# A change to a kernel

A Trainium2 kernel in Tile for eight cores. Each change is traced through the code before it is run; then its result is given, and at the end why.

## The inputs

From the reference program:

~~~python
kernel_name = 'mk_sandwich_d1_jaxref_r8_e04fa8'
_drawn_inputs = setup_float32
def setup_float32(seed: int=0):
    np.random.seed(seed)
    _w = jnp.asarray
    def _L0_attn_setup():
        import jax, jax.numpy as jnp
        import numpy as np
        DIM = 256
        HIDDEN = 256
        HEADS = 4
        HD = HIDDEN // HEADS
        EPS = 1e-06
        BATCH = 4
        SEQ = 256
        key = jax.random.key(0)
        k0, k1, k2, k3 = jax.random.split(key, 4)
        s = 0.02
        x = jax.random.normal(k0, (BATCH, SEQ, DIM), dtype=jnp.float32)
        W_in = jax.random.normal(k1, (HIDDEN, DIM), dtype=jnp.float32) * s
        W_gate = jax.random.normal(k2, (4 * HIDDEN, HIDDEN), dtype=jnp.float32) * s
        b_gate = jnp.zeros((4 * HIDDEN,), dtype=jnp.float32)
        rms_w = jnp.ones((HD,), dtype=jnp.float32)
        W_out = jax.random.normal(k3, (DIM, HIDDEN), dtype=jnp.float32) * s
        return {'x': x, 'W_in': W_in, 'W_gate': W_gate, 'b_gate': b_gate, 'rms_w': rms_w, 'W_out': W_out}
    _L0_attn_in = _L0_attn_setup()
    def _L0_ffn_setup():
        import jax, jax.numpy as jnp
        import numpy as np
        ALPHA = 1.702
        LIMIT = 7.0
        TOP_K = 4
        B, S, H = (1, 128, 256)
        E, D = (16, 256)
        key = jax.random.key(0)
        ks = jax.random.split(key, 7)
        s = 0.02
        return {'hidden_states': jax.random.normal(ks[0], (B, S, H), dtype=jnp.float32), 'router_weight': jax.random.normal(ks[1], (E, H), dtype=jnp.float32) * s, 'router_bias': jax.random.normal(ks[2], (E,), dtype=jnp.float32) * s, 'gate_up_proj': jax.random.normal(ks[3], (E, H, 2 * D), dtype=jnp.float32) * s, 'gate_up_proj_bias': jax.random.normal(ks[4], (E, 2 * D), dtype=jnp.float32) * s, 'down_proj': jax.random.normal(ks[5], (E, D, H), dtype=jnp.float32) * s, 'down_proj_bias': jax.random.normal(ks[6], (E, H), dtype=jnp.float32) * s}
    _L0_ffn_in = _L0_ffn_setup()
    _d = {'L0_attn_x': _L0_attn_in['x'], 'L0_attn_W_in': _L0_attn_in['W_in'], 'L0_attn_W_gate': _L0_attn_in['W_gate'], 'L0_attn_b_gate': _L0_attn_in['b_gate'], 'L0_attn_rms_w': _L0_attn_in['rms_w'], 'L0_attn_W_out': _L0_attn_in['W_out'], 'L0_ffn_router_weight': _L0_ffn_in['router_weight'], 'L0_ffn_router_bias': _L0_ffn_in['router_bias'], 'L0_ffn_gate_up_proj': _L0_ffn_in['gate_up_proj'], 'L0_ffn_gate_up_proj_bias': _L0_ffn_in['gate_up_proj_bias'], 'L0_ffn_down_proj': _L0_ffn_in['down_proj'], 'L0_ffn_down_proj_bias': _L0_ffn_in['down_proj_bias']}
    _x0 = _d['L0_attn_x']
    _d['L0_attn_x'] = jax.random.normal(jax.random.fold_in(jax.random.key(0), 1), (16, 256, 256), dtype=_x0.dtype)
    del _x0
    return _d
def setup_float32(seed=0):
    import zlib
    import numpy as np
    out = dict(_drawn_inputs(seed))
    spreads = {'L0_attn_b_gate': (0.0, 0.1), 'L0_attn_rms_w': (1.0, 0.2)}
    factors = {}
    for name, (base, spread) in spreads.items():
        noise = np.random.default_rng([zlib.crc32(name.encode()), seed]).standard_normal(out[name].shape)
        drawn = base * np.exp(spread * noise) if base else spread * noise
        out[name] = jnp.asarray(drawn.astype(out[name].dtype))
    for name, factor in factors.items():
        out[name] = (out[name] * factor).astype(out[name].dtype)
    return out
def setup_inputs():
    return {k: jnp.asarray(v).astype(jnp.bfloat16) for k, v in setup_float32(0).items()}
~~~

## The kernel

This version passes the check below. Lines that stand in the diff are not repeated here, as marked.

~~~python
from concourse import mybir, bass
from concourse.masks import make_identity
import math
dt = mybir.dt
# ... lines 5 to 13 stand in the diff
    nc = tc.nc
    V, S, G, T, D = nc.vector, nc.scalar, nc.gpsimd, nc.tensor, nc.sync
    c7 = 11.914 / (1.0 + math.exp(-11.914))
    with (
# ... lines 18 to 28 stand in the diff
        def gbank(dtype=F32, n=512):
            return pg.tile([128, n], dtype, name="gu", tag="gu")
        x_src = ins["L0_attn_x"][:].rearrange("b (p n) d -> b p n d", p=128)
# ... lines 32 to 54 stand in the diff
        V.memset(ho32[64:128, 1:2], 1.0 / 64)
        hones = cp.tile([128, 2], F32R, name="hones")
        V.tensor_copy(hones[:], ho32[:])
        on32 = cp.tile([1, 128], F32, name="on32")
# ... lines 59 to 141 stand in the diff
            gv = gub[:].rearrange("e (kd p two) -> e two kd p", kd=2, two=2)
            for gu in range(2):
# ... lines 144 to 355 stand in the diff
~~~

## The check

Each version is built for the chip and then run in the instruction-level simulator with its race detector on. The run must end, and the outputs must be finite and agree with the reference within bounds. A version can fail by a data race, a semaphore race, a deadlock, NaN or inf, wrong values, a read of memory that it has not written, or a refusal by the build. The simulator fills memory that was never written with NaN and refuses most reads of bytes that still belong to an earlier tile. Tile gives a tile its slot at its first write; tiles of one tag take their slots in the order in which the code first writes them, while other ready work may be reordered; a deadlock over slots is found when the kernel is built.

## Change 1, to the kernel above

~~~diff
--- before.py
+++ after.py
@@ -5,9 +5,10 @@
 AF = mybir.ActivationFunctionType
 OP = mybir.AluOpType
 AX = mybir.AxisListType.X
+ET = mybir.EngineType
 BF, F32, F32R = dt.bfloat16, dt.float32, dt.float32r
 E = 16
-LAG = 3
+LAG = 5
 def input_shard_spec():
     return {"L0_attn_x": (("core_a", "core_b", "hbm"), None, None)}
 def kernel(tc, ins, outs):
@@ -18,11 +19,12 @@
         tc.sbuf_pool(name="const", bufs=1) as cp,
         tc.sbuf_pool(name="wts", bufs=1) as wp,
         tc.sbuf_pool(name="act", bufs=1) as ap,
-        tc.sbuf_pool(name="moe", bufs=6) as mp,
+        tc.sbuf_pool(name="moe", bufs=8) as mp,
         tc.tile_pool(name="dram", bufs=1, space=bass.MemoryType.DRAM) as dp,
         tc.psum_pool(name="pa", bufs=3) as pa,
         tc.psum_pool(name="pg", bufs=4) as pg,
         tc.psum_pool(name="po", bufs=1) as po,
+        tc.manual_schedule(engines={ET.PE, ET.Activation, ET.DVE, ET.Pool, ET.SP}),
     ):
         def abank(dtype=F32, n=512):
             return pa.tile([128, n], dtype, name="at", tag="at")
@@ -32,23 +34,50 @@
         x_sb = [cp.tile([128, 2, 256], BF, name=f"x_sb{b}") for b in range(2)]
         D.dma_start(x_sb[0][:], x_src[0])
         win = cp.tile([128, 2, 256], BF, name="win")
-        D.dma_start(win[:], ins["L0_attn_W_in"][:].rearrange("(k p) d -> p k d", p=128))
-        wg = cp.tile([128, 4, 2, 256], BF, name="wg")
-        wg_src = ins["L0_attn_W_gate"][:].rearrange("(hp two t j) h -> hp two j t h", hp=2, two=2, t=4)
+        S.dma_start(win[:], ins["L0_attn_W_in"][:].rearrange("(k p) d -> p k d", p=128))
+        wg = [cp.tile([128, 4, 256], BF, name=f"wg{i}") for i in range(2)]
+        wg_src = ins["L0_attn_W_gate"][:].rearrange("(i r p) h -> i p r h", i=2, p=128)
+        for i in range(2):
+            D.dma_start(wg[i][:], wg_src[i])
+        wz = cp.tile([128, 512], BF, name="wz")
+        V.memset(wz[:], 0.0)
+        idf = cp.tile([128, 128], F32, name="idf")
+        make_identity(nc, idf[:])
+        small = cp.tile([9, 128], BF, name="small")
+        bg_src = ins["L0_attn_b_gate"][:].rearrange("(hp two t j) -> hp t two j", hp=2, two=2, t=4)
         for hp in range(2):
-            for two in range(2):
-                D.dma_start(wg[64 * two:64 * two + 64, :, hp, :], wg_src[hp, two])
+            G.dma_start(small[4 * hp:4 * hp + 4, :].rearrange("t (two j) -> t two j", two=2), bg_src[hp])
+        rms = ins["L0_attn_rms_w"][:].rearrange("(o j) -> o j", o=1)
+        G.dma_start(small[8:9, :].rearrange("o (two j) -> o two j", two=2), rms.unsqueeze(1).broadcast_to([1, 2, 64]))
         wout = cp.tile([128, 2, 256], BF, name="wout")
         D.dma_start(wout[:], ins["L0_attn_W_out"][:].rearrange("(k p) d -> p k d", p=128))
         D.dma_start(x_sb[1][:], x_src[1])
-        wz = cp.tile([128, 256], BF, name="wz")
-        V.memset(wz[:], 0.0)
-        idf = cp.tile([128, 128], F32, name="idf")
-        make_identity(nc, idf[:])
+        gub = cp.tile([16, 512], BF, name="gub")
+        D.dma_start(gub[:], ins["L0_ffn_gate_up_proj_bias"][:])
+        wr = cp.tile([16, 256], BF, name="wr")
+        D.dma_start(wr[:], ins["L0_ffn_router_weight"][:])
+        br = cp.tile([1, 16], BF, name="br")
+        D.dma_start(br[:], ins["L0_ffn_router_bias"][:].rearrange("(o e) -> o e", o=1))
+        db = cp.tile([16, 256], BF, name="db")
+        D.dma_start(db[:], ins["L0_ffn_down_proj_bias"][:])
+        wgu, wd = [], []
+        gu_src = ins["L0_ffn_gate_up_proj"][:].rearrange("e (k p) n -> e p k n", p=128)
+        d_src = ins["L0_ffn_down_proj"][:].rearrange("e (k p) n -> e p k n", p=128)
+        for e in range(E):
+            a = wp.tile([128, 2, 512], BF, name=f"wgu{e}")
+            D.dma_start(a[:], gu_src[e])
+            b = wp.tile([128, 2, 256], BF, name=f"wd{e}")
+            D.dma_start(b[:], d_src[e])
+            wgu.append(a)
+            wd.append(b)
+        S.preload_act_table_set("exp_and_others")
         idb = cp.tile([128, 128], BF, name="idb")
         V.tensor_copy(idb[:], idf[:])
         idr = cp.tile([128, 128], F32R, name="idr")
         V.tensor_copy(idr[:], idf[:])
+        cen = cp.tile([128, 2, 128], F32R, name="cen")
+        V.tensor_scalar(cen[:, 0, :], idf[:], -1.0 / 256, None, op0=OP.add)
+        V.tensor_scalar(cen[:, 1, :], idf[:], 0.0, -1.0 / 256, op0=OP.mult, op1=OP.add)
         ho32 = cp.tile([128, 2], F32, name="ho32")
         V.memset(ho32[:], 0.0)
         V.memset(ho32[0:64, 0:1], 1.0 / 64)
@@ -59,83 +88,67 @@
         V.memset(on32[:], 1.0)
         ones = cp.tile([1, 128], F32R, name="ones")
         V.tensor_copy(ones[:], on32[:])
+        eps6 = cp.tile([128, 1], F32, name="eps6")
+        V.memset(eps6[:], 1e-6)
         mhalf = cp.tile([128, 8], F32, name="mhalf")
         V.memset(mhalf[:], -0.5)
-        small = cp.tile([9, 128], BF, name="small")
-        bg_src = ins["L0_attn_b_gate"][:].rearrange("(hp two t j) -> hp t two j", hp=2, two=2, t=4)
-        for hp in range(2):
-            G.dma_start(small[4 * hp:4 * hp + 4, :].rearrange("t (two j) -> t two j", two=2), bg_src[hp])
-        rms = ins["L0_attn_rms_w"][:].rearrange("(o j) -> o j", o=1)
-        G.dma_start(small[8:9, 0:64], rms)
-        G.dma_start(small[8:9, 64:128], rms)
-        gub = cp.tile([16, 512], BF, name="gub")
-        G.dma_start(gub[:], ins["L0_ffn_gate_up_proj_bias"][:])
-        wr = cp.tile([16, 256], BF, name="wr")
-        G.dma_start(wr[:], ins["L0_ffn_router_weight"][:])
-        br = cp.tile([1, 16], BF, name="br")
-        G.dma_start(br[:], ins["L0_ffn_router_bias"][:].rearrange("(o e) -> o e", o=1))
-        db = cp.tile([16, 256], BF, name="db")
-        G.dma_start(db[:], ins["L0_ffn_down_proj_bias"][:])
-        wgu, wd = [], []
-        gu_src = ins["L0_ffn_gate_up_proj"][:].rearrange("e (k p) n -> e p k n", p=128)
-        d_src = ins["L0_ffn_down_proj"][:].rearrange("e (k p) n -> e p k n", p=128)
-        for e in range(E):
-            a = wp.tile([128, 2, 512], BF, name=f"wgu{e}")
-            D.dma_start(a[:], gu_src[e])
-            b = wp.tile([128, 2, 256], BF, name=f"wd{e}")
-            D.dma_start(b[:], d_src[e])
-            wgu.append(a)
-            wd.append(b)
-        def rsqrt(out, src, eps, shape, nm):
-            t = ap.tile(shape, F32, name="vt" + nm)
-            V.tensor_scalar(t[:], src, eps, None, op0=OP.add)
-            n = 1
-            for s in shape[1:]:
-                n *= s
-            G.tensor_tensor(out, t[:], mhalf[:, 0:n], op=OP.pow)
-        def stats(src_of, nm):
+        def warm(n):
+            p = gbank()
+            for i in range(n):
+                T.matmul(p[:], wz[:, 0:128], wz[:], start=True, stop=True)
+        def stats(src_of, nm, rdt=F32):
             mv = ap.tile([128, 2, 2], F32, name="mv" + nm)
-            for n in range(2):
-                st = ap.tile([128, 6], F32, name=f"st{nm}{n}")
-                V.bn_stats(st[:], src_of(n))
-                V.bn_aggr(mv[:, n, :], st[:])
-            rs = ap.tile([128, 2], F32, name="rs" + nm)
-            rsqrt(rs[:], mv[:, :, 1], 1e-5, [128, 2], nm)
+            st = [ap.tile([128, 6], F32, name=f"st{nm}{n}") for n in range(2)]
+            for n in range(2):
+                V.bn_stats(st[n][:], src_of(n))
+            for n in range(2):
+                V.bn_aggr(mv[:, n, :], st[n][:])
+            rs = ap.tile([128, 2], rdt, name="rs" + nm)
+            t = ap.tile([128, 2], F32, name="vt" + nm)
+            V.tensor_scalar(t[:], mv[:, :, 1], 1e-5, None, op0=OP.add)
+            G.tensor_tensor(rs[:], t[:], mhalf[:, 0:2], op=OP.pow)
             return mv, rs
-        p = gbank()
-        for i in range(14):
-            T.matmul(p[:, 0:256], wz[:, 0:128], wz[:], start=True, stop=True)
         winT = cp.tile([128, 2, 256], F32R, name="winT")
+        wcT = cp.tile([128, 2, 256], F32R, name="wcT")
         woutT = cp.tile([128, 2, 256], F32R, name="woutT")
-        wgT = cp.tile([128, 2, 8, 128], F32R, name="wgT")
+        wgT = cp.tile([128, 2, 4, 4, 64], F32R, name="wgT")
         sv = cp.tile([128, 9], F32, name="sv")
         svh = cp.tile([128, 9], F32, name="svh")
         wrT = cp.tile([128, 2, 16], F32R, name="wrT")
         brr = cp.tile([1, 16], F32R, name="brr")
         bgate = cp.tile([128, 2, 16], F32, name="bgate")
         bup = cp.tile([128, 2, 16], F32, name="bup")
-        def prep_win():
+        def prep_win_t():
             p = gbank(BF, 1024)
             for k in range(2):
                 for m in range(2):
                     T.transpose(p[:, (k * 2 + m) * 128:(k * 2 + m + 1) * 128], win[:, m, k * 128:(k + 1) * 128], idb[:])
-            S.activation(winT[:].rearrange("p k h -> p (k h)"), p[:, 0:512], AF.Copy)
-        def prep_wg(k):
+            V.tensor_copy(winT[:].rearrange("p k h -> p (k h)"), p[:, 0:512])
+        def prep_win_c():
+            p = gbank()
+            for kd in range(2):
+                for k in range(2):
+                    T.matmul(p[:, kd * 256:(kd + 1) * 256], cen[:, 0 if k == kd else 1, :], winT[:, k, :], start=(k == 0), stop=(k == 1))
+            V.tensor_copy(wcT[:].rearrange("p k h -> p (k h)"), p[:])
+        def prep_wg(k, eng):
             p = gbank(BF, 1024)
-            for m in range(8):
-                T.transpose(p[:, m * 128:(m + 1) * 128], wg[:, m // 2, m % 2, k * 128:(k + 1) * 128], idb[:])
-            S.activation(wgT[:, k].rearrange("p m j -> p (m j)"), p[:], AF.Copy)
+            for r in range(8):
+                T.transpose(p[:, r * 128:(r + 1) * 128], wg[r // 4][:, r % 4, k * 128:(k + 1) * 128], idb[:])
+            src = p[:].rearrange("p (q t j) -> p t q j", q=4, t=4)
+            if eng is S:
+                S.activation(wgT[:, k], src, AF.Copy)
+            else:
+                V.tensor_copy(wgT[:, k], src)
         def prep_sv():
             p = gbank(BF, 1024)
             T.transpose(p[:, 0:9], small[:], idb[0:9, 0:9])
             V.tensor_copy(sv[:], p[:, 0:9])
             V.tensor_scalar(svh[:], sv[:], 0.5, None, op0=OP.mult)
-        def prep_rest():
-            p = gbank(BF, 1024)
+        def prep_rest_pe():
+            p1 = gbank(BF, 1024)
             for k in range(2):
                 for m in range(2):
-                    T.transpose(p[:, (k * 2 + m) * 128:(k * 2 + m + 1) * 128], wout[:, m, k * 128:(k + 1) * 128], idb[:])
-            V.tensor_scalar(woutT[:].rearrange("p k h -> p (k h)"), p[:, 0:512], 0.5, None, op0=OP.mult)
+                    T.transpose(p1[:, (k * 2 + m) * 128:(k * 2 + m + 1) * 128], wout[:, m, k * 128:(k + 1) * 128], idb[:])
             p = gbank(BF, 1024)
             for k in range(2):
                 T.transpose(p[:, k * 16:(k + 1) * 16], wr[:, k * 128:(k + 1) * 128], idb[0:16, 0:16])
@@ -144,212 +157,279 @@
                 for kd in range(2):
                     o = 32 + (gu * 2 + kd) * 16
                     T.transpose(p[:, o:o + 16], gv[:, gu, kd, :], idb[0:16, 0:16])
+            return p1, p
+        def prep_rest_v(p1, p):
+            V.tensor_scalar(woutT[:].rearrange("p k h -> p (k h)"), p1[:, 0:512], 0.5, None, op0=OP.mult)
             V.tensor_copy(wrT[:].rearrange("p k e -> p (k e)"), p[:, 0:32])
             V.tensor_scalar(bgate[:].rearrange("p k e -> p (k e)"), p[:, 32:64], 1.702, None, op0=OP.mult)
             V.tensor_scalar(bup[:].rearrange("p k e -> p (k e)"), p[:, 64:96], 1.0, None, op0=OP.add)
             V.tensor_copy(brr[:], br[:])
-        x1s, zbs, scTs, sbcs = [None, None], [None, None], [None, None], [None, None]
-        def attn(b):
+        class B:
+            pass
+        bs = [B(), B()]
+        for b in range(2):
+            s = bs[b]
             t_ = f"_{b}"
-            x = x_sb[b]
-            mv1, rs1 = stats(lambda n: x[:, n, :], "1" + t_)
-            if b == 0:
-                prep_win()
-                prep_wg(0)
-                prep_wg(1)
-                prep_sv()
-            yield
-            xn = ap.tile([128, 2, 256], F32, name="xn" + t_)
-            p = abank()
-            for n in range(2):
-                V.tensor_scalar(xn[:, n, :], x[:, n, :], mv1[:, n, 0:1], rs1[:, n:n + 1], op0=OP.subtract, op1=OP.mult)
+            s.t_ = t_
+            s.x = x_sb[b]
+            s.xT = ap.tile([128, 2, 256], F32R, name="xT" + t_)
+            s.R = ap.tile([128, 256], F32, name="R" + t_)
+            s.xpT = ap.tile([128, 2, 256], F32R, name="xpT" + t_)
+            for nm in ("gf", "gi", "gc", "go", "c"):
+                setattr(s, nm, ap.tile([128, 2, 256], F32, name=nm + t_))
+            s.c2 = ap.tile([128, 2, 256], F32R, name="c2" + t_)
+            s.rx = ap.tile([128, 2, 4, 64], F32R, name="rx" + t_)
+            s.hT = ap.tile([128, 2, 256], F32R, name="hT" + t_)
+            s.x1 = ap.tile([128, 2, 256], F32, name="x1" + t_)
+            s.sh = ap.tile([128, 2], F32, name="sh" + t_)
+            s.xn = ap.tile([128, 2, 256], F32, name="xn" + t_)
+            s.zb = ap.tile([128, 2, 256], BF, name="zb" + t_)
+            s.zr = ap.tile([128, 2, 256], F32R, name="zr" + t_)
+            s.lg = ap.tile([128, 2, 16], F32, name="lg" + t_)
+            s.m8 = ap.tile([128, 2, 8], F32, name="m8" + t_)
+            s.ex = ap.tile([128, 2, 16], F32, name="ex" + t_)
+            s.den = ap.tile([128, 2, 16], F32, name="den" + t_)
+            s.sm = ap.tile([128, 2], F32, name="sm" + t_)
+            s.scT = ap.tile([16, 256], BF, name="scT" + t_)
+            s.scr = dp.tile([16, 256], BF, name="scr" + t_)
+            s.sbc = [ap.tile([128, 4, 256], BF, name=f"sbc{q}" + t_) for q in range(4)]
+        def s_xT(s):
+            p = abank(BF, 1024)
             for k in range(2):
                 for n in range(2):
-                    T.transpose(p[:, k * 256 + n * 128:k * 256 + (n + 1) * 128], xn[:, n, k * 128:(k + 1) * 128], idf[:])
-            xnT = ap.tile([128, 2, 256], F32R, name="xnT" + t_)
-            V.tensor_copy(xnT[:].rearrange("p k (t n) -> p k n t", n=2), p[:].rearrange("p (k n t) -> p k n t", k=2, n=2))
-            yield
+                    T.transpose(p[:, k * 256 + n * 128:k * 256 + (n + 1) * 128], s.x[:, n, k * 128:(k + 1) * 128], idb[:])
+            S.activation(s.xT[:].rearrange("p k (t n) -> p k n t", n=2), p[:, 0:512].rearrange("p (k n t) -> p k n t", k=2, n=2), AF.Copy)
+        def s_ln1(s):
+            s.mv1, s.rs1 = stats(lambda n: s.x[:, n, :], "1" + s.t_, F32R)
+        def s_R(s):
             p = abank()
+            for n in range(2):
+                T.matmul(p[:, n * 128:(n + 1) * 128], s.rs1[:, n:n + 1].broadcast_to([128, 128]), idr[:], start=True, stop=True)
+            S.activation(s.R[:].rearrange("p (t n) -> p n t", n=2), p[:, 0:256].rearrange("p (n t) -> p n t", n=2), AF.Copy)
+        def s_xp_mm(s):
+            s.pxp = abank()
             for m in range(2):
                 for k in range(2):
-                    T.matmul(p[:, m * 256:(m + 1) * 256], winT[:, k, m * 128:(m + 1) * 128], xnT[:, k, :], start=(k == 0), stop=(k == 1))
-            xpT = ap.tile([128, 2, 256], F32R, name="xpT" + t_)
-            V.tensor_copy(xpT[:].rearrange("p k t -> p (k t)"), p[:])
-            yield
-            def gate(t):
-                p = abank()
-                for hp in range(2):
-                    for k in range(2):
-                        T.matmul(p[:, hp * 256:(hp + 1) * 256], wgT[:, k, t * 2 + hp, :], xpT[:, k, :], start=(k == 0), stop=(k == 1))
-                return p
-            gf = ap.tile([128, 2, 256], F32, name="gf" + t_)
-            gi = ap.tile([128, 2, 256], F32, name="gi" + t_)
-            gc = ap.tile([128, 2, 256], F32, name="gc" + t_)
-            go = ap.tile([128, 2, 256], F32, name="go" + t_)
-            c = ap.tile([128, 2, 256], F32, name="c" + t_)
-            c2 = ap.tile([128, 2, 256], F32R, name="c2" + t_)
-            pf, pi, pc = gate(1), gate(0), gate(3)
-            pm = None
+                    T.matmul(s.pxp[:, m * 256:(m + 1) * 256], wcT[:, k, m * 128:(m + 1) * 128], s.xT[:, k, :], start=(k == 0), stop=(k == 1))
+        def s_xp(s):
+            V.tensor_tensor(s.xpT[:], s.pxp[:].rearrange("p (m t) -> p m t", m=2), s.R[:].unsqueeze(1).broadcast_to([128, 2, 256]), op=OP.mult)
+        def s_gate_mm(s, t):
+            p = gbank()
             for hp in range(2):
-                sl = slice(hp * 256, (hp + 1) * 256)
-                S.activation(gf[:, hp, :], pf[:, sl], AF.Tanh, scale=0.5, bias=svh[:, hp * 4 + 1:hp * 4 + 2])
-                S.activation(gc[:, hp, :], pc[:, sl], AF.Tanh, bias=sv[:, hp * 4 + 3:hp * 4 + 4])
-                S.activation(gi[:, hp, :], pi[:, sl], AF.Exp, bias=sv[:, hp * 4:hp * 4 + 1])
-            for hp in range(2):
-                V.tensor_scalar(gf[:, hp, :], gf[:, hp, :], 0.5, 0.5, op0=OP.mult, op1=OP.add)
-                V.tensor_tensor(gi[:, hp, :], gi[:, hp, :], gc[:, hp, :], op=OP.mult)
-                V.tensor_tensor_scan(c[:, hp, :], gf[:, hp, :], gi[:, hp, :], 0.0, op0=OP.mult, op1=OP.add)
-                V.tensor_tensor(c2[:, hp, :], c[:, hp, :], c[:, hp, :], op=OP.mult)
-                if hp == 0:
-                    yield
-            po_ = gate(2)
-            for hp in range(2):
-                S.activation(go[:, hp, :], po_[:, hp * 256:(hp + 1) * 256], AF.Tanh, scale=0.5, bias=svh[:, hp * 4 + 2:hp * 4 + 3])
-            if b == 0:
-                prep_rest()
-            yield
+                for k in range(2):
+                    T.matmul(p[:, hp * 256:(hp + 1) * 256], wgT[:, k, t, 2 * hp:2 * hp + 2, :].rearrange("p q j -> p (q j)"), s.xpT[:, k, :], start=(k == 0), stop=(k == 1))
+            return p
+        def s_gates(s):
+            s.pf, s.pc, s.pi = s_gate_mm(s, 1), s_gate_mm(s, 3), s_gate_mm(s, 0)
+            s.po = s_gate_mm(s, 2)
+        def s_gact(s, hp):
+            sl = slice(hp * 256, (hp + 1) * 256)
+            S.activation(s.gf[:, hp, :], s.pf[:, sl], AF.Tanh, scale=0.5, bias=svh[:, hp * 4 + 1:hp * 4 + 2])
+            S.activation(s.gc[:, hp, :], s.pc[:, sl], AF.Tanh, bias=sv[:, hp * 4 + 3:hp * 4 + 4])
+            S.activation(s.gi[:, hp, :], s.pi[:, sl], AF.Exp, bias=sv[:, hp * 4:hp * 4 + 1])
+            G.tensor_scalar(s.gf[:, hp, :], s.gf[:, hp, :], 0.5, 0.5, op0=OP.mult, op1=OP.add)
+        def s_oact(s, hp):
+            S.activation(s.go[:, hp, :], s.po[:, hp * 256:(hp + 1) * 256], AF.Tanh, scale=0.5, bias=svh[:, hp * 4 + 2:hp * 4 + 3])
+        def s_scan(s, hp):
+            V.tensor_tensor(s.gi[:, hp, :], s.gi[:, hp, :], s.gc[:, hp, :], op=OP.mult)
+            V.tensor_tensor_scan(s.c[:, hp, :], s.gf[:, hp, :], s.gi[:, hp, :], 0.0, op0=OP.mult, op1=OP.add)
+        def s_c2(s, hp):
+            S.activation(s.c2[:, hp, :], s.c[:, hp, :], AF.Square)
+        def s_cn(s, hp):
             pm = abank()
-            for hp in range(2):
-                for n in range(2):
-                    T.matmul(pm[:, hp * 4 + n * 2:hp * 4 + n * 2 + 2], c2[:, hp, n::2], hones[:], start=True, stop=True)
-            rc = ap.tile([128, 2, 4], F32, name="rc" + t_)
-            rx = ap.tile([128, 2, 4, 64], F32R, name="rx" + t_)
-            for hp in range(2):
-                rsqrt(rc[:, hp, :], pm[:, hp * 4:hp * 4 + 4], 1e-6, [128, 4], f"c{hp}" + t_)
-                V.tensor_copy(rx[:, hp], rc[:, hp, :].unsqueeze(2).broadcast_to([128, 4, 64]))
-            yield
+            for n in range(2):
+                T.matmul(pm[:, n * 2:n * 2 + 2], s.c2[:, hp, n::2], hones[:], start=True, stop=True)
+            vt = ap.tile([128, 4], F32, name=f"vtc{hp}" + s.t_)
+            rc = ap.tile([128, 4], F32, name=f"rc{hp}" + s.t_)
+            S.activation(vt[:], pm[:, 0:4], AF.Identity, bias=eps6[:])
+            G.tensor_tensor(rc[:], vt[:], mhalf[:, 0:4], op=OP.pow)
+            V.tensor_copy(s.rx[:, hp], rc[:].unsqueeze(2).broadcast_to([128, 4, 64]))
             pr = abank()
-            for hp in range(2):
-                for n in range(2):
-                    T.matmul(pr[:, hp * 256 + n * 128:hp * 256 + (n + 1) * 128],
-                             rx[:, hp, 2 * n:2 * n + 2, :].rearrange("p a j -> p (a j)"), idr[:], start=True, stop=True)
-            hT = ap.tile([128, 2, 256], F32R, name="hT" + t_)
-            for hp in range(2):
-                cv = c[:, hp, :].rearrange("p (t n) -> p n t", n=2)
-                V.tensor_tensor(cv, cv, pr[:, hp * 256:(hp + 1) * 256].rearrange("p (n t) -> p n t", n=2), op=OP.mult)
-                S.activation(c[:, hp, :], c[:, hp, :], AF.Tanh, scale=sv[:, 8:9])
-                V.scalar_tensor_tensor(hT[:, hp, :], go[:, hp, :], 1.0, c[:, hp, :], op0=OP.add, op1=OP.mult)
-            yield
-            p = abank()
-            for n in range(2):
-                for k in range(2):
-                    T.matmul(p[:, n * 256:(n + 1) * 256], hT[:, k, n::2], woutT[:, k, :], start=(k == 0), stop=(k == 1))
-            mv2, rs2 = stats(lambda n: p[:, n * 256:(n + 1) * 256], "2" + t_)
-            yield
-            x1 = ap.tile([128, 2, 256], F32, name="x1" + t_)
-            x1s[b] = x1
-            for n in range(2):
-                V.tensor_scalar(x1[:, n, :], p[:, n * 256:(n + 1) * 256], mv2[:, n, 0:1], rs2[:, n:n + 1], op0=OP.subtract, op1=OP.mult)
-                V.tensor_tensor(x1[:, n, :], x1[:, n, :], x[:, n, :], op=OP.add)
-            mv3, rs3 = stats(lambda n: x1[:, n, :], "3" + t_)
-            yield
-            for n in range(2):
-                V.tensor_scalar(xn[:, n, :], x1[:, n, :], mv3[:, n, 0:1], rs3[:, n:n + 1], op0=OP.subtract, op1=OP.mult)
-            p = abank()
+            for n in range(2):
+                T.matmul(pr[:, n * 128:(n + 1) * 128],
+                         s.rx[:, hp, 2 * n:2 * n + 2, :].rearrange("p a j -> p (a j)"), idr[:], start=True, stop=True)
+            cv = s.c[:, hp, :].rearrange("p (t n) -> p n t", n=2)
+            V.tensor_tensor(cv, cv, pr[:, 0:256].rearrange("p (n t) -> p n t", n=2), op=OP.mult)
+        def s_tanh(s, hp):
+            S.activation(s.c[:, hp, :], s.c[:, hp, :], AF.Tanh, scale=sv[:, 8:9])
+            V.scalar_tensor_tensor(s.hT[:, hp, :], s.go[:, hp, :], 1.0, s.c[:, hp, :], op0=OP.add, op1=OP.mult)
+        def s_out(s):
+            s.pao = [abank(), abank()]
             for k in range(2):
                 for n in range(2):
-                    T.transpose(p[:, k * 256 + n * 128:k * 256 + (n + 1) * 128], xn[:, n, k * 128:(k + 1) * 128], idf[:])
-            zb = ap.tile([128, 2, 256], BF, name="zb" + t_)
-            zr = ap.tile([128, 2, 256], F32R, name="zr" + t_)
-            zbs[b] = zb
-            V.tensor_copy(zb[:].rearrange("p k t -> p (k t)"), p[:])
-            S.activation(zr[:].rearrange("p k t -> p (k t)"), p[:], AF.Copy)
-            yield
+                    T.matmul(s.pao[n][:, 0:256], s.hT[:, k, n::2], woutT[:, k, :], start=(k == 0), stop=(k == 1))
+            s.mv2, s.rs2 = stats(lambda n: s.pao[n][:, 0:256], "2" + s.t_)
+        def s_x1(s):
+            for n in range(2):
+                V.scalar_tensor_tensor(s.x1[:, n, :], s.pao[n][:, 0:256], s.rs2[:, n:n + 1], s.x[:, n, :], op0=OP.mult, op1=OP.add)
+            s.mv3, s.rs3 = stats(lambda n: s.x1[:, n, :], "3" + s.t_)
+            V.tensor_tensor(s.sh[:], s.mv2[:, :, 0], s.rs2[:], op=OP.mult)
+        def s_z(s):
+            for n in range(2):
+                V.tensor_scalar(s.xn[:, n, :], s.x1[:, n, :], s.mv3[:, n, 0:1], s.rs3[:, n:n + 1], op0=OP.subtract, op1=OP.mult)
+            p = [abank(), abank()]
+            for n in range(2):
+                for k in range(2):
+                    T.transpose(p[k][:, n * 128:(n + 1) * 128], s.xn[:, n, k * 128:(k + 1) * 128], idf[:])
+            V.tensor_copy(s.zb[:, 0, :], p[0][:, 0:256])
+            S.activation(s.zb[:, 1, :], p[1][:, 0:256], AF.Copy)
+            V.tensor_copy(s.zr[:, 0, :], p[0][:, 0:256])
+            S.activation(s.zr[:, 1, :], p[1][:, 0:256], AF.Copy)
+        def s_router(s):
             p = abank()
             for n in range(2):
                 o = p[:, n * 16:(n + 1) * 16]
                 for k in range(2):
-                    T.matmul(o, zr[:, k, n * 128:(n + 1) * 128], wrT[:, k, :], start=(k == 0), stop=False)
+                    T.matmul(o, s.zr[:, k, n * 128:(n + 1) * 128], wrT[:, k, :], start=(k == 0), stop=False)
                 T.matmul(o, ones[:], brr[:], start=False, stop=True)
-            lg = ap.tile([128, 2, 16], F32, name="lg" + t_)
-            V.tensor_copy(lg[:].rearrange("p n e -> p (n e)"), p[:, 0:32])
-            m8 = ap.tile([128, 2, 8], F32, name="m8" + t_)
-            for n in range(2):
-                V.max(m8[:, n, :], lg[:, n, :])
-            ex = ap.tile([128, 2, 16], F32, name="ex" + t_)
-            V.tensor_tensor(ex[:], lg[:], m8[:, :, 0:1].broadcast_to([128, 2, 16]), op=OP.subtract)
-            S.activation(ex[:], ex[:], AF.Exp)
-            V.tensor_tensor(lg[:], lg[:], m8[:, :, 3:4].broadcast_to([128, 2, 16]), op=OP.is_ge)
-            V.tensor_tensor(ex[:], ex[:], lg[:], op=OP.mult)
-            sm = ap.tile([128, 2], F32, name="sm" + t_)
-            V.tensor_reduce(sm[:], ex[:], op=OP.add, axis=AX)
-            V.reciprocal(sm[:], sm[:])
-            V.tensor_tensor(ex[:], ex[:], sm[:].unsqueeze(2).broadcast_to([128, 2, 16]), op=OP.mult)
-            yield
+            V.tensor_copy(s.lg[:].rearrange("p n e -> p (n e)"), p[:, 0:32])
+            for n in range(2):
+                V.max(s.m8[:, n, :], s.lg[:, n, :])
+            V.tensor_tensor(s.ex[:], s.lg[:], s.m8[:, :, 0:1].broadcast_to([128, 2, 16]), op=OP.subtract)
+            S.activation(s.ex[:], s.ex[:], AF.Tanh, scale=0.5)
+            V.tensor_tensor(s.lg[:], s.lg[:], s.m8[:, :, 3:4].broadcast_to([128, 2, 16]), op=OP.is_ge)
+        def s_score(s):
+            V.tensor_scalar(s.den[:], s.ex[:], -1.0, 1.0, op0=OP.mult, op1=OP.add)
+            V.scalar_tensor_tensor(s.ex[:], s.ex[:], 1.0, s.lg[:], op0=OP.add, op1=OP.mult)
+            V.reciprocal(s.den[:], s.den[:])
+            V.tensor_tensor(s.ex[:], s.ex[:], s.den[:], op=OP.mult)
+            V.tensor_reduce(s.sm[:], s.ex[:], op=OP.add, axis=AX)
+            V.reciprocal(s.sm[:], s.sm[:])
+            V.tensor_tensor(s.ex[:], s.ex[:], s.sm[:].unsqueeze(2).broadcast_to([128, 2, 16]), op=OP.mult)
+        def s_bc(s):
             p = abank()
             for n in range(2):
-                T.transpose(p[0:16, n * 128:(n + 1) * 128], ex[:, n, :], idf[:])
-            scT = ap.tile([16, 256], BF, name="scT" + t_)
-            scTs[b] = scT
-            V.tensor_copy(scT[:], p[0:16, 0:256])
-            scr = dp.tile([16, 256], BF, name="scr" + t_)
-            D.dma_start(scr[:], scT[:])
-            sbc = ap.tile([128, 16, 256], BF, name="sbc" + t_)
-            sbcs[b] = sbc
+                T.transpose(p[0:16, n * 128:(n + 1) * 128], s.ex[:, n, :], idf[:])
+            V.tensor_copy(s.scT[:], p[0:16, 0:256])
+            D.dma_start(s.scr[:], s.scT[:])
             for q in range(4):
-                D.dma_start(sbc[:, q * 4:(q + 1) * 4, :], scr[q * 4:(q + 1) * 4, :].partition_broadcast(128))
-            yield
-        def ffn(b):
-            zb, sbc, scT = zbs[b], sbcs[b], scTs[b]
-            acc = po.tile([128, 2, 256], F32, name="acc", tag="acc")
-            pend = []
-            def down(e, a):
-                if e == 0:
-                    for n in range(2):
-                        T.matmul(acc[:, n, :], scT[:, n * 128:(n + 1) * 128], db[:], start=(n == 0), stop=False, skip_group_check=True)
+                D.dma_start(s.sbc[q][:], s.scr[q * 4:(q + 1) * 4, :].partition_broadcast(128))
+        def down(s, e, a):
+            if e == 0:
+                s.acc = po.tile([128, 2, 256], F32, name="acc", tag="acc")
                 for n in range(2):
+                    T.matmul(s.acc[:, n, :], s.scT[:, n * 128:(n + 1) * 128], db[:], start=(n == 0), stop=False, skip_group_check=True)
+            for n in range(2):
+                for k in range(2):
+                    T.matmul(s.acc[:, n, :], a[:, k, n * 128:(n + 1) * 128], wd[e][:, k, :],
+                             start=False, stop=(e == E - 1 and k == 1), skip_group_check=True)
+        pend = []
+        def expert(s, e, flush=False, hold=False):
+            w = wgu[e][:].rearrange("p k (c two) -> p k two c", two=2)
+            pt = []
+            for gu in range(2):
+                p = gbank()
+                for m in range(2):
                     for k in range(2):
-                        T.matmul(acc[:, n, :], a[:, k, n * 128:(n + 1) * 128], wd[e][:, k, :],
-                                 start=False, stop=(e == E - 1 and k == 1), skip_group_check=True)
-            for e in range(E):
-                w = wgu[e][:].rearrange("p k (c two) -> p k two c", two=2)
-                pt = []
-                for gu in range(2):
-                    p = gbank()
-                    for m in range(2):
-                        for k in range(2):
-                            T.matmul(p[:, m * 256:(m + 1) * 256], w[:, k, gu, m * 128:(m + 1) * 128], zb[:, k, :], start=(k == 0), stop=(k == 1))
-                    pt.append(p)
-                g = mp.tile([128, 2, 256], BF, name="g", tag="g")
-                u = mp.tile([128, 2, 256], BF, name="u", tag="u")
-                for m in range(2):
-                    S.activation(g[:, m, :], pt[0][:, m * 256:(m + 1) * 256], AF.Silu, scale=1.702, bias=bgate[:, m, e:e + 1])
-                S.activation(u[:, 0, :], pt[1][:, 0:256], AF.Identity, bias=bup[:, 0, e:e + 1])
-                V.tensor_scalar(u[:, 1, :], pt[1][:, 256:512], bup[:, 1, e:e + 1], 8.0, op0=OP.add, op1=OP.min)
-                V.tensor_scalar(u[:], u[:], 8.0, -6.0, op0=OP.min, op1=OP.max)
-                V.tensor_scalar(g[:], g[:], c7, 1.0 / 1.702, op0=OP.min, op1=OP.mult)
-                V.tensor_tensor(g[:], g[:], u[:], op=OP.mult)
-                a = mp.tile([128, 2, 256], BF, name="a", tag="a")
-                G.tensor_tensor(a[:], g[:], sbc[:, e:e + 1, :].broadcast_to([128, 2, 256]), op=OP.mult)
-                pend.append((e, a))
-                if len(pend) > LAG:
-                    down(*pend.pop(0))
-                yield
-            while pend:
+                        T.matmul(p[:, m * 256:(m + 1) * 256], w[:, k, gu, m * 128:(m + 1) * 128], s.zb[:, k, :], start=(k == 0), stop=(k == 1))
+                pt.append(p)
+            g = mp.tile([128, 2, 256], BF, name="g", tag="g")
+            u = mp.tile([128, 2, 256], BF, name="u", tag="u")
+            for m in range(2):
+                S.activation(g[:, m, :], pt[0][:, m * 256:(m + 1) * 256], AF.Silu, scale=1.702, bias=bgate[:, m, e:e + 1])
+            S.activation(u[:, 0, :], pt[1][:, 0:256], AF.Identity, bias=bup[:, 0, e:e + 1])
+            V.tensor_scalar(g[:], g[:], c7, 1.0 / 1.702, op0=OP.min, op1=OP.mult)
+            V.tensor_scalar(u[:, 1, :], pt[1][:, 256:512], bup[:, 1, e:e + 1], 8.0, op0=OP.add, op1=OP.min)
+            V.tensor_scalar(u[:], u[:], 8.0, -6.0, op0=OP.min, op1=OP.max)
+            V.tensor_tensor(g[:], g[:], u[:], op=OP.mult)
+            a = mp.tile([128, 2, 256], BF, name="a", tag="a")
+            G.tensor_tensor(a[:], g[:], s.sbc[e // 4][:, e % 4:e % 4 + 1, :].broadcast_to([128, 2, 256]), op=OP.mult)
+            pend.append((s, e, a))
+            while len(pend) > (0 if flush else LAG) and not hold:
                 down(*pend.pop(0))
-            yield acc
-        def finish(b, acc):
-            t_ = f"_{b}"
-            mv4, rs4 = stats(lambda n: acc[:, n, :], "4" + t_)
+        def finish(s, b):
+            t_ = s.t_
+            mv4, rs4 = stats(lambda n: s.acc[:, n, :], "4" + t_)
             y = ap.tile([128, 2, 256], F32, name="y" + t_)
             ob = ap.tile([128, 512], BF, name="ob" + t_)
-            for n in range(2):
-                V.tensor_scalar(y[:, n, :], acc[:, n, :], mv4[:, n, 0:1], rs4[:, n:n + 1], op0=OP.subtract, op1=OP.mult)
-                V.tensor_tensor(ob[:, n * 256:(n + 1) * 256], y[:, n, :], x1s[b][:, n, :], op=OP.add)
+            dd = ap.tile([128, 2], F32, name="dd" + t_)
+            V.tensor_tensor(dd[:], mv4[:, :, 0], rs4[:], op=OP.mult)
+            V.tensor_tensor(dd[:], dd[:], s.sh[:], op=OP.add)
+            for n in range(2):
+                V.scalar_tensor_tensor(y[:, n, :], s.acc[:, n, :], rs4[:, n:n + 1], s.x1[:, n, :], op0=OP.mult, op1=OP.add)
+                V.tensor_scalar(ob[:, n * 256:(n + 1) * 256], y[:, n, :], dd[:, n:n + 1], None, op0=OP.subtract)
             every = ap.tile([128, 8, 512], BF, name="every" + t_)
             with tc.collective(replica_groups=[list(range(8))], shared_outs=[every[:]], sems=1) as cc:
                 (recv,) = cc.sems
                 cc.remote_dma_broadcast_einops(every[:], ob[:], remote_sem=recv, repeat="R p f -> S p R f")
                 cc.wait_inc(recv, 16, acquire=[every[:]])
             D.dma_start(outs[0][:].rearrange("(r b) (p n) d -> b p r (n d)", b=2, p=128)[b], every[:])
-        for _ in attn(0):
-            pass
-        a1 = attn(1)
-        for acc in ffn(0):
-            next(a1, None)
-        for _ in a1:
-            pass
-        finish(0, acc)
-        for acc in ffn(1):
-            pass
-        finish(1, acc)
+        a, c = bs
+        warm(5)
+        s_xT(a)
+        s_ln1(a)
+        prep_win_t()
+        prep_wg(0, S)
+        prep_win_c()
+        s_xp_mm(a)
+        s_R(a)
+        prep_wg(1, S)
+        s_xp(a)
+        prep_sv()
+        s_gates(a)
+        s_gact(a, 0)
+        s_xT(c)
+        s_ln1(c)
+        s_gact(a, 1)
+        s_scan(a, 0)
+        s_c2(a, 0)
+        s_oact(a, 0)
+        s_oact(a, 1)
+        s_scan(a, 1)
+        s_cn(a, 0)
+        s_c2(a, 1)
+        s_R(c)
+        s_xp_mm(c)
+        p1, p2 = prep_rest_pe()
+        s_xp(c)
+        s_cn(a, 1)
+        s_tanh(a, 0)
+        s_gates(c)
+        prep_rest_v(p1, p2)
+        s_tanh(a, 1)
+        s_out(a)
+        s_gact(c, 0)
+        s_gact(c, 1)
+        s_x1(a)
+        s_oact(c, 0)
+        s_oact(c, 1)
+        s_z(a)
+        expert(a, 0)
+        s_router(a)
+        expert(a, 1)
+        s_score(a)
+        s_bc(a)
+        expert(a, 2)
+        s_scan(c, 0)
+        expert(a, 3)
+        s_scan(c, 1)
+        s_c2(c, 0)
+        expert(a, 4)
+        s_c2(c, 1)
+        expert(a, 5)
+        s_cn(c, 0)
+        expert(a, 6)
+        s_cn(c, 1)
+        expert(a, 7)
+        s_tanh(c, 0)
+        s_tanh(c, 1)
+        expert(a, 8)
+        s_out(c)
+        expert(a, 9)
+        s_x1(c)
+        expert(a, 10)
+        s_z(c)
+        expert(a, 11)
+        s_router(c)
+        expert(a, 12)
+        s_score(c)
+        s_bc(c)
+        for e in range(13, 16):
+            expert(a, e)
+        for e in range(5):
+            expert(c, e)
+        finish(a, 0)
+        expert(c, 5, hold=True)
+        for e in range(6, 16):
+            expert(c, e, flush=(e == 15))
+        finish(c, 1)
~~~

### Trace

1. The hunks in order, without judgement.
 - Header: `ET` added; `LAG` goes from 3 to 5.
 - Pools: `moe` goes from 6 to 8 slots for each of `g`, `u`, `a`. `tc.manual_schedule` names PE, Activation, DVE, Pool and SP. PSUM stays `pa` 3 + `pg` 4 + `po` 1 = 8 banks.
 - Loads: `win` moves to the Activation queue; `wg` becomes two tiles [128,4,256]; `small` row 8 is filled by one broadcast DMA; weight loads move up; `wz` becomes 512 wide; `cen`, `eps6`, `wcT` are new.
 - Prep: `wgT` becomes [128,2,4,4,64]; `prep_win_c` and the split `prep_rest_pe`/`prep_rest_v` are new.
 - Attention: generators become stage functions on `bs[0]`, `bs[1]`. LN1 is folded into `wcT` and `R`. `sbc` becomes four tiles [128,4,256].
 - MoE: `expert`, `down`, a shared `pend`, `hold`, `flush`.
 - Tail: a fixed order of stage calls.

2. Weight layout. Do the new `wgT` columns keep the gate order? Row = i·512 + r·128 + p, and `wg[r // 4][:, r % 4, ...]` goes to columns r·128, so column c of `p` is row c = (q t j) with q = 2·hp + two. The copy goes through `"p (q t j) -> p t q j"`. `wgT[:, k, t, 2 * hp:2 * hp + 2, :]` then gives 128 contiguous columns (two j), as `svh` and `sv` expect. The layout agrees.

3. LN1. `cen[:, 0]` is I − 1/256 and `cen[:, 1]` is −1/256, so `wcT[:, kd]` = Σk cen·winT[:, k] is the centred weight. In `s_R` the stationary operand is `rs1[:, n:n+1].broadcast_to([128, 128])`; with `idr` moving, output column t holds rs1[t] on every partition. Both `xT` and `R` store token 2t + n through `(t n)`. `s_xp` has one PSUM input, `pxp`, and one SBUF input, `R`. The producers of `rs1` and `idr` write F32R, and `G.tensor_tensor(rs[:], ...)` has SBUF operands only. The algebra holds. On a zero step in an F32R stationary operand the Trainium skill gives no explicit prohibition; its fast-load step range includes zero but does not apply to fp32, so this is left as a small risk.

4. `gu` slots, four of them. Startup takes warm, win_t, wg0, win_c, wg1, sv, each drained by a copy (warm has no reader). `s_gates(a)` takes four; their last readers are `s_gact(a, 1)` and `s_oact(a, 1)`. `prep_rest_pe` takes two and `s_gates(c)` takes four more, so the last two need `p1` and `p2` back. Their readers are in `prep_rest_v`, which is called after `s_gates(c)`. Does PE wait on DVE in a circle? DVE work before it, `s_xp(c)`, `s_cn(a, 1)`, `s_tanh(a, 0)`, needs only PE work issued before `s_gates(c)`. DVE reaches `prep_rest_v` with PE blocked, and PE resumes. There is no cycle.

5. `at` slots, three. `s_xT(a)`, `pxp`, and R take three; `s_xT(c)` reuses the first after its Copy. `s_cn` takes `pm` then `pr`, both read inside `s_cn`. `s_out(a)` holds two until `s_x1(a)`; `s_z(a)` comes after that. Between `s_out(c)` and `s_x1(c)` only `expert(a, 9)` runs, which takes `gu`. These slots close too.

6. `a` slots and `acc`. In steady state, expert i pops down(i−5), and slot i needs down(i−8), popped at i−3. After `expert(a, 15)`, `pend` holds a11 to a15. Experts c0 to c4 pop these, so `finish(a, 0)` reads a complete `acc`. `expert(c, 5, hold=True)` leaves six pending; c6 makes seven and pops c0 and c1. `a` number 22 needs the slot of number 14, already consumed. down(c,0) takes `acc` after `finish(a, 0)` in the printed order. Nothing circular appears.

7. Later algebra. `s_x1` leaves mean2·rs2 inside `x1`, a per-token constant that LN3 removes; `finish` subtracts `dd` = mean4·rs4 + `sh`. In `s_score`, (1+t)/(1−t) with t = tanh(z/2) equals exp(z), and z ≤ 0 keeps the denominator at 1 or more. `scT` is read first by down(a,0), at `expert(a, 5)`, after `s_bc(a)`. These agree.

8. Who writes `sbc` before its first read? The only write is in `s_bc`: `D.dma_start(s.sbc[q][:], s.scr[...])`. The read is in `expert`: `G.tensor_tensor(a[:], g[:], s.sbc[e // 4][:, e % 4:e % 4 + 1, :]...)`. `expert` contains no yield and does not defer this line; `pend` and `hold` delay only `down`. The calls run:
 - `s_z(a)`
 - `expert(a, 0)`: Pool reads `sbc[0][:, 0:1, :]` of batch 0
 - `s_router(a)`
 - `expert(a, 1)`: Pool reads `sbc[0][:, 1:2, :]`
 - `s_score(a)`, `s_bc(a)`: first write of `sbc[0]`
 - `expert(a, 2)`: reads `sbc[0][:, 2:3, :]`, now written.

9. Could a dependency put the DMA ahead of those two reads? Dependencies come from access history as the code issues them. At `expert(a, 0)` no write of `sbc_0` exists, so the read has no producer. The later DMA becomes a write after a read and must follow the Pool instruction. Manual order on Pool and SP does not invert that. The old code had `for _ in attn(0): pass`, which ran the score DMAs before any `ffn(0)` expert; that order is gone.

10. Could other data stand in those bytes? `sbc` tiles have unique names in `act` with one buffer, and for them the loop over `bs` only calls `ap.tile`. A tile gets its slot at first write, so at the read the tile has neither data nor a written slot. If the read reaches memory, it is NaN fill, and down(a,0) and down(a,1) would carry it into `acc`. Either way the first event is the read of unwritten memory.

11. Batch 1 for comparison. `s_bc(c)` is called after `expert(a, 12)`, and `expert(c, 0)` after `expert(a, 15)`, so its reads follow the write. The fault is limited to experts 0 and 1 of batch 0.

12. Space, roughly: `act` about 94 KiB, `wts` 48, `moe` 24, `const` about 28, near 194 KiB against about 208 usable. The margin is above 5 KiB.

13. Weighing. The read of `sbc[0]` in `expert(a, 0)` is certain on every schedule, since its write is ordered after it. The zero-step stationary operand is only possible as a refusal. NaN would be a consequence of the same read. The forecast is failure by reading memory that was never written.

Verdict before the run: it reads memory that it has not written, or goes out of bounds (chance of passing: 4 in 100).

### Result

The version read memory that it had not written, or went out of bounds.

~~~text
concourse.bass_interp.WorkerFailure: Worker process crashed during simulation: 1 (exit code 1), 2 (exit code 1), 3 (exit code 1), 4 (exit code 1), 5 (exit code 1), 6 (exit code 1), 7 (exit code 1), 8 (exit code 1)
Worker 1 raised RuntimeError: Attempt to read data for sbuf tensor sbc0_0_269 (id: 92) accessed memory that's uninitialized
(The other workers' errors are in this exception's `raised`, and on stderr.)
~~~

## Trying a fix

Step 8 found it: the message's `sbc0_0_269` is `s.sbc[0]` of batch 0, which `expert(a, 0)` reads on Pool before `s_bc(a)` first writes it. Both early experts must follow `s_bc(a)`; the printed call order is the one place that decides this.

~~~diff
--- before.py
+++ after.py
@@ -395,9 +395,9 @@
         s_oact(c, 1)
         s_z(a)
-        expert(a, 0)
         s_router(a)
-        expert(a, 1)
         s_score(a)
         s_bc(a)
+        expert(a, 0)
+        expert(a, 1)
         expert(a, 2)
         s_scan(c, 0)
~~~

All four `sbc` writes of batch 0 now precede its first Pool read, as batch 1 already has it. Router, score and broadcast need no expert result, and use only `at` slots whose readers come earlier. The order of experts, `pend`, the eight `moe` slots and the space total stay the same. What remains is a fault in the later experts, `hold` or `finish` that the crash hid, which seems less likely than a pass. Chance of passing: 87 in 100.

The patched version passed the check.

The run confirms the order of write and read; the patched version was not run on a chip. The patch cures the fault but orders more than needed: the matmuls of experts 0 and 1 read no `sbc`, yet now follow the router stages, so that interleaving is given up. "the one place that decides this" is false: delaying only the multiply inside `expert`, with the use of its result, is another place to mend.

## Why change 1 failed

By the code and the run, a read takes its producer only from earlier code, so a DMA issued later can only follow it. The original kernel multiplied inside its expert loop too, but `for _ in attn(0): pass` issued the score DMAs before `ffn(0)`.

A chip would meet the fault too (not run): by the code, Pool would multiply by leftover SBUF bytes, and nothing would make batch 0's sum right.

The trace in hindsight. The forecast was right. Step 8 decided it, and step 9 showed that the DMA could not move ahead of the reads.

Step 12 is low in "`act` about 94 KiB": the large tiles alone take 47.5 KiB per batch, 95 KiB for two, before the statistics. Its `const` is about 1 KiB low as well: the printed tiles come to about 29 KiB. The total still stays below 208. Step 7 is false in that `scT` is read first by down(a,0): `D.dma_start(s.scr[:], s.scT[:])` inside `s_bc(a)` reads it first. That read follows the `V.tensor_copy` that writes `scT`, so the slip does no harm.

The result settles that space was found and that the build took the zero-step stationary operand doubted in step 3. The patched version keeps that operand and passes, so there it is no fault in the simulator; a chip was not run. The patched version also keeps the pools that steps 4 and 5 counted, and the stage order except that experts 0 and 1 of batch 0 now follow `s_bc(a)`.

To carry over. When stages of a kernel are interleaved by hand, list for each tile the call that first writes it and the call that first reads it, and compare them in the order of the calls. A lag that delays only the final consumer does not protect a read made earlier in the same stage.
